# A change to a kernel

A Trainium2 kernel in raw Bass. Each change is traced through the code before it is run; then its result is given, and at the end why.

## The inputs

From the reference program:

~~~python
kernel_name = 'mk_flamingo_gated_d1_seqx_r4_c8bf11'
~~~

The reference program's inputs, by name, type and shape:

~~~text
x: float32 [4, 512, 512]
itok_BxS_13_99985: int32 [4, 512]
ctx_2048: float32 [4, 512, 512]
g_xattn: float32 [1]
g_ffn: float32 [1]
L0_ffn_ln1_w: float32 [512]
L0_ffn_ln2_w: float32 [512]
L0_ffn_Wq: float32 [512, 512]
L0_ffn_Wk: float32 [512, 512]
L0_ffn_Wv: float32 [512, 512]
L0_ffn_Wo: float32 [512, 512]
L0_ffn_A: float32 [512, 16]
L0_ffn_B: float32 [16, 2048]
L0_ffn_W_in_base: float32 [2048, 512]
L0_ffn_W_up_base: float32 [2048, 512]
L0_ffn_W_down: float32 [512, 2048]
~~~

## The kernel

This version passes the check below. Parts that the changes do not touch are left out, as marked.

~~~python
from contextlib import ExitStack
import concourse.bass as bass
from concourse import mybir
F32 = mybir.dt.float32
F32R = mybir.dt.float32r
I32 = mybir.dt.int32
ALU = mybir.AluOpType
ACT = mybir.ActivationFunctionType
AXX = mybir.AxisListType.X
P = 128
NB, S, D = 4, 512, 512
T = NB * S
DT = D // P
TT = S // P
NT = T // P
E = 4
PER_EXPERT = 25000 // E
ITEMS = T // P + E - 1
EW = DT * D
H, HD, R = 16, 32, 16
QH = P // HD
NQ = H // QH
F = 2048
NCH = F // P
CW = 2 * DT * P
LN_EPS, RMS_EPS = 1e-5, 1e-6
MASKED = -1e30
SCALE = float(HD) ** -0.5
MOD_SCALE = 0.1
HI, LO = 0, 1
Q_LO, Q_HI, K_HI, K_LO = range(4)
GATE, UP, YS, QKB, ATT = (0, 6), (3, 7), (1, 2, 4, 5), 3, 7
# ... lines 33 to 40 stand in the diff
LAST_DVE, LAST_POOL = (3, 0, 2), (1,)
POOL_ROWS = len(NORM_POOL) * (H - 1) + len(LAST_POOL)
# ... lines 43 to 50 stand in the diff
GROUP_OF = {i: g for g, items in enumerate(GROUPS) for i in items}
IC = 20
FIRST_ITEMS = TT + E - 1
# ... lines 54 to 61 stand in the diff
    with ctx:
        def sb(name, shape, dt=F32):
            return ctx.enter_context(nc.sbuf_tensor(name, shape, dt))
        def sem(name):
            return ctx.enter_context(nc.semaphore(name))
        res = nc.dram_tensor("residual", [T, D], F32).ap()
        ys = nc.dram_tensor("y_rows", [T + P, D], F32).ap()
        big = sb("big", [P, NT, D])
        xt = big[:, 0:4, :]
        hb = big[:, 4:8, :]
        flat = big[:, :, :].rearrange("p a b -> p (a b)")
        x1 = big[:, 8:12, :]
        x1f = flat[:, 4096:4096 + TT * D]
        hbf = flat[:, 2048:2048 + TT * D]
        prob = [flat[:, at:at + PACKED] for at in (4096, 4096 + PACKED, 2048)]
        vp = flat[:, 6656:6656 + TT * H * R].rearrange("p (t h r) -> p t h r", t=TT, h=H)
# ... lines 78 to 85 left out
        vp_rows = flat[:, 6656:6656 + TT * H * R].rearrange("p (t c) -> p t c", t=TT)
        wqk_v = wstage[:, :, :].rearrange("p m (d c) -> p m d c", d=DT)
        wo_raw, wv_raw = flat[:, 0:EW], flat[:, EW:2 * EW]
        braw = stream[0:R, 0, 0:F]
# ... lines 90 to 95 left out
        vw = sb("vw", [P, 2, DT, H * R], F32R)
        apad = sb("apad", [P, DT, P], F32R)
        zst = sb("zst", [96, S], F32R)
# ... lines 99 to 109 left out
        araw = sb("araw", [P, DT, R])
# ... lines 111 to 114 left out
        gather_rows = sb("gather_rows", [P, R])
        bd = sb("bd", [P, DT, QH, R])
# ... lines 117 to 150 left out
        asc = sb("asc", [P, DT, R])
# ... lines 152 to 158 left out
        rr = sb("rr", [P, 2, 4])
# ... lines 160 to 165 left out
        haT, att_low, zrow = xi[0:R, :], ysb[0:R, :], sil[0:R, :]
        turned = [{4: act_sb[:, :], 5: sil[:, :], 6: xi[:, 0:256]},
                  {4: flat[:, 3328:3840], 5: flat[:, 7680:8192], 6: flat[:, 3840:4096]}]
        bank = [ctx.enter_context(nc.psum_tensor(f"bank{k}", [P, 512], F32)) for k in range(8)]
        ids_in, small_in, a_in, wqk_in = sem("ids_in"), sem("small_in"), sem("a_in"), sem("wqk_in")
        wo_in, wv_in, b_in = sem("wo_in"), sem("wv_in"), sem("b_in")
        exp_in = [sem(f"exp_in{e}") for e in range(E)]
        exp_hi, exp_lo = sem("exp_hi"), sem("exp_lo")
        const_ok, iota_ok, bd_zero = sem("const_ok"), sem("iota_ok"), sem("bd_zero")
        pool_own, dve_own, act_own = sem("pool_own"), sem("dve_own"), sem("act_own")
        onehot_ok, ranks_ok, index_ok, items_ok = sem("onehot_ok"), sem("ranks_ok"), sem("index_ok"), sem("items_ok")
        rows_ok, place_ok, inv_ok, issued = (sem(n) for n in ("rows_ok", "place_ok", "inv_ok", "issued"))
        zeros_ok, bst_zero = sem("zeros_ok"), sem("bst_zero")
        row_in = [sem(f"row_in{k}") for k in range(NS)]
        norm_ok, xn_ok = sem("norm_ok"), sem("xn_ok")
        woa_ok, bd_ok, vw_mm, vw_hi, prep_ok = sem("woa_ok"), sem("bd_ok"), sem("vw_mm"), sem("vw_hi"), sem("prep_ok")
        tanh_ok, wqk_ok = sem("tanh_ok"), sem("wqk_ok")
        a_hi, b_hi = sem("a_hi"), sem("b_hi")
        x_turned, xt_hi, xt_lo = sem("x_turned"), sem("xt_hi"), sem("xt_lo")
        h_done, h_silu, h_gated = sem("h_done"), sem("h_silu"), sem("h_gated")
        a_turned, at_hi, at_lo = sem("a_turned"), sem("at_hi"), sem("at_lo")
        y_done, y_copied, y_stored = sem("y_done"), sem("y_copied"), sem("y_stored")
        x1_in, y_in, res_out, res_in = sem("x1_in"), sem("y_in"), sem("res_out"), sem("res_in")
        ln_ok, hb_ok, fin_ok = sem("ln_ok"), sem("hb_ok"), sem("fin_ok")
        hb_turned, ht_hi, ht_lo = sem("hb_turned"), sem("ht_hi"), sem("ht_lo")
        vp_done, vpa_ok, vpb_ok = sem("vp_done"), sem("vpa_ok"), sem("vpb_ok")
        ha_done, ha_low, ha_ok = sem("ha_done"), sem("ha_low"), sem("ha_ok")
        wq_hi, wq_lo = sem("wq_hi"), sem("wq_lo")
        qk_done, qk_hi, qk_lo = sem("qk_done"), sem("qk_hi"), sem("qk_lo")
        stk = [sem(f"stk{k}") for k in range(2)]
        rows_made = sem("rows_made")
        s_done, nb_ok, exp_ok = sem("s_done"), sem("nb_ok"), sem("exp_ok")
        pn_ok, pn_pool = sem("pn_ok"), sem("pn_pool")
        p_turned, pt_act, pt_dve, pv_done = sem("p_turned"), sem("pt_act"), sem("pt_dve"), sem("pv_done")
        at_low, at_sum, mod_ok, z_ok, zs_hi, zs_ok = (sem(n) for n in ("at_low", "at_sum", "mod_ok", "z_ok", "zs_hi", "zs_ok"))
        cg_in = [sem(f"cg_in{k}") for k in range(2)]
# ... lines 202 to 207 stand in the diff
        def prob_rows(head, qt):
            at = SCORE[qt][2]
            return prob[head % NP][:, at:at + P * (qt + 1)]
        def gu_view(cols):
            return cols.rearrange("p (m d f) -> p m d f", m=2, d=DT)
        def loads_of(b, c):
            half = c // 2
            return b * (16 * NCH // 2) + half * 16 + 16
        def ring(i):
            return big[:, RING[i % NS], :]
        def landings(i):
            return 16 * (i // NS + 1)
# ... lines 220 to 227 left out
        def _(sp):
# ... lines 229 to 260 left out
            def load_stack(b, q, j):
                g = b * NQ + q
                if j == 0:
                    sp.wait_ge(qk_lo, g * 2 + 2)
                    if q:
                        sp.wait_ge(s_done, g * (3 * QH) - 3)
                elif q == 0 and j == 1:
                    pass
                else:
                    sp.wait_ge(s_done, g * (3 * QH) + (j - 1) * 3)
# ... lines 271 to 298 left out
            def batch(b, more, first=False):
# ... lines 300 to 303 left out
                for j in range(2, QH):
# ... lines 305 to 307 left out
                for q in range(1, NQ):
                    for j in range(QH):
# ... lines 310 to 325 left out
            sp.wait_ge(y_stored, 16 * FIRST_ITEMS)
# ... lines 327 to 334 left out
            sp.wait_ge(y_stored, 16 * ITEMS)
# ... lines 336 to 339 left out
        def _(pool):
# ... lines 341 to 344 left out
            g.affine_select(out=tri[:, :], in_=ones[:, :], compare_op=ALU.is_gt, fill=0.0,
                            base=0, pattern=[[1, P]], channel_multiplier=-1).then_inc(const_ok, 1)
            g.affine_select(out=ident[:, :], in_=ident[:, :], compare_op=ALU.not_equal, fill=1.0,
                            base=0, pattern=[[-1, P]], channel_multiplier=1).then_inc(const_ok, 1)
# ... lines 349 to 359 left out
            g.affine_select(out=masks[:, S - P:S], in_=masks[:, S - P:S], compare_op=ALU.is_ge, fill=MASKED,
                            base=0, pattern=[[-1, P]], channel_multiplier=1).then_inc(const_ok, 1)
            def weights_high(b, q, which):
                pool.wait_ge(qk_done, (b * NQ + q - 1) * 2 + which + 1)
                g.tensor_copy(wqs[:, HI, which, :, :], wqk_v[:, which, :, q * P:q * P + P]).then_inc(wq_hi, 1)
            def weights_low(b, q, which):
                pool.wait_ge(wq_hi, (b * NQ + q) * 2 + which + 1)
                g.tensor_tensor(wqs[:, LO, which, :, :], wqk_v[:, which, :, q * P:q * P + P],
                                wqs[:, HI, which, :, :].bitcast(F32), ALU.subtract).then_inc(wq_lo, 1)
# ... lines 369 to 375 left out
            def scatter(i):
                pool.wait_ge(y_copied, i + 1)
                g.indirect_dma_start(ys, bass.IndirectOffsetOnAxis(ap=sidx[:, i:i + 1], axis=0),
                                     ysb[:, :], None).then_inc(y_stored, 16)
            def turn(i):
                for k in range(NS + 2 if i else NS, NS + 3):
                    if i + k < ITEMS:
# ... lines 383 to 398 left out
            g.tensor_copy(apad[:, :, 0:R], asc[:, :, :]).then_inc(pool_own, 1)
            pool.wait_ge(pool_own, 10)
            g.tensor_tensor(apad[:, :, 32:32 + R], asc[:, :, :], apad[:, :, 0:R].bitcast(F32),
                            ALU.subtract).then_inc(apad_ok, 1)
# ... lines 403 to 408 left out
                ins = g.tensor_scalar(wqk_v[:, 1, dt, :], wqk_v[:, 1, dt, :], lns[:, 0, dt:dt + 1], None, ALU.mult)
            ins.then_inc(wqk_ok, 1)
            for i in range(5 + DT, ITEMS):
                turn(i)
                if i == ITEMS - 4:
                    for which in range(2):
                        weights_low(0, 0, which)
            def normalise(n):
                pool.wait_ge(rr_ok, n + 1)
                for qt in NORM_POOL if n % H < H - 1 else LAST_POOL:
                    rows = prob_rows(n % H, qt)
                    g.tensor_scalar(rows, rows, rr[:, n % 2, qt:qt + 1], None, ALU.mult).then_inc(pn_pool, 1)
# ... lines 421 to 429 stand in the diff
                            normalise((b * NQ + q) * QH + j + 1)
# ... lines 431 to 436 stand in the diff
        @block.tensor
        def _(pe):
            def split_product(dst, lhs, rhs, tiles, start=True, stop=True, skip=False):
                n = len(PARTS) * tiles
                i = 0
                for k in range(tiles):
                    for pl, pr in PARTS:
                        mm = pe.matmul(dst, lhs(pl, k), rhs(pr, k), start=start and i == 0,
                                       stop=stop and i == n - 1, skip_group_check=skip)
                        i += 1
                return mm
            pe.wait_ge(const_ok, 2)
# ... lines 449 to 452 left out
            def out_products(ct):
                for dt in range(DT):
                    mm = pe.matmul(bank[1][:, ct * R:ct * R + R],
# ... lines 456 to 502 left out
            def second_product(w, i, first=False):
                pe.wait_ge(at_lo, i + 1)
                if not first:
                    pe.wait_ge(y_copied, i)
                split_product(bank[YB][:, :], lambda p, k: aTs[:, p, k * P:k * P + P],
                              lambda p, k: wflat[:, p, bass.ds(w + k * D, D)], DT).then_inc(y_done, 1)
            def weight_of(i):
                return pe.value_load(itab[0:1, bass.ds(i, 1)], min_val=0, max_val=(E - 1) * EW)
# ... lines 511 to 522 left out
            second_product(0, 0, first=True)
            turn_act(1)
            for i in range(2, E):
                first_product(own_expert(i), i)
                turn_x(i + 1)
                second_product((i - 1) * EW, i - 1)
                turn_act(i)
            pe.wait_ge(items_ok, 1)
            first_product(weight_of(E), E)
            turn_x(E + 1)
            second_product((E - 1) * EW, E - 1)
# ... lines 534 to 541 left out
            def item_step(i):
                first_product(weight_of(i), i)
                turn_x(i + 1)
                second_product(weight_of(i - 1), i - 1)
                turn_act(i)
            last = ITEMS - 1
            with pe.Fori(E + 1, last - 2) as i:
                item_step(i)
            for i in (last - 2, last - 1):
                item_step(i)
                if i == last - 2:
                    pe.wait_ge(prep_ok, 1)
                for dt in (0, 1) if i == last - 2 else (2, 3):
                    turn_rows(0, (dt,), FIRST_ROWS)
# ... lines 556 to 564 stand in the diff
                    pe.wait_ge(wq_lo, n * 2 + which + 1)
                    if q and to == QKB:
                        pe.wait_ge(qk_lo, n * 2 + which)
                tiles = DT if half is None else DT // 2
                at = tiles if half == 1 else 0
                mm = split_product(bank[to][:, :], lambda p, k: wqs[:, p, which, at + k, :],
                                   lambda p, k: hT[:, p, at + k, :], tiles,
# ... lines 572 to 577 stand in the diff
                mm = pe.matmul(bank[bk][:, col:col + w], stack[:, par, 0, qt * P:qt * P + P],
                               stack[:, par, 1, 0:w], start=start, stop=True, skip_group_check=True)
                if qt != 2:
                    mm.then_inc(s_done, 1)
            def scores_last(n, par, loads, first=False):
                pe.wait_ge(stk[par], loads)
                if not first:
                    pe.wait_ge(nb_ok, n * 4 - 3)
                score_rows(par, 3, True)
            def scores_middle(n, par, first=False):
                if not first:
                    pe.wait_ge(nb_ok, n * 4 - 1)
                score_rows(par, 2, True)
                score_rows(par, 0, False)
            def scores_second(n, par, first=False):
                if not first:
                    pe.wait_ge(nb_ok, n * 4)
                score_rows(par, 1, True)
            def scores(n, par, loads, first=False):
                scores_last(n, par, loads, first)
                scores_middle(n, par, first)
                scores_second(n, par, first)
# ... lines 600 to 613 left out
            def wait_probs(n):
                pe.wait_ge(pn_ok, n + 1)
                last = n % H == H - 1
                pe.wait_ge(pn_pool, n // H * POOL_ROWS + (POOL_ROWS if last else (n % H + 1) * len(NORM_POOL)))
            def stack_loads(b, head):
                return (b * (H // 2) + head // 2) * 48 + 48
            def project_part(b, head):
                q, j = head // QH, head % QH
                if q < NQ - 2:
                    project(b, q + 2, j // 2, half=j % 2)
            def low_rank_part(b, half):
                if half == 0:
                    pe.wait_ge(nb_ok, (b + 1) * H * 4)
                for k in (2 * half, 2 * half + 1):
                    for part in (HI, LO):
                        mm = pe.matmul(bank[LOW_RANK][:, :], apad[:, k, :], hT[:, part, k, :],
                                       start=k == 0 and part == HI, stop=k == DT - 1 and part == LO,
                                       skip_group_check=True)
# ... lines 632 to 639 stand in the diff
                    pe.wait_ge(cg_lo, b * NCH + 1)
                if UP_FROM <= head < UP_FROM + UP_PARTS:
# ... lines 642 to 647 stand in the diff
                def attend(kt, begin, end, quadrant):
                    bk, col, _ = TURNED[kt]
                    wide = R * min(2, H - head)
                    return pe.matmul(bank[ATT][32 * quadrant:32 * quadrant + wide, begin:end],
                                     vp_rows[:, kt, R * head:R * head + wide],
                                     turned[j % 2][bk][:, col + begin - kt * P:col + end - kt * P],
                                     start=head == 0, stop=False, skip_group_check=True)
                def attend_all():
                    if head == 0:
                        pe.wait_ge(vpa_ok, b + 1)
                        pe.wait_ge(vpb_ok, b + 1)
                    pe.wait_ge(pt_act, n * 2 + 2)
                    pe.wait_ge(pt_dve, n + 1)
                    if head < QUADRANTS:
                        for kt in range(TT):
                            mm = attend(kt, kt * P, S, (kt + head) % QUADRANTS)
                    else:
# ... lines 665 to 687 stand in the diff
            def modulate(par):
                pe.matmul(bank[GATE[par]][:, :], bchunk[:, par, :], zst[:, :], start=False,
                          stop=True).then_inc(g_done, 1)
            def up_product(par):
                split_product(bank[UP[par]][:, :], lambda p, k: wch[:, par, p, (DT + k) * P:(DT + k) * P + P],
                              lambda p, k: hT[:, p, k, :], DT).then_inc(u_done, 1)
            def up_part(par, part):
                n = DT * len(PARTS) // UP_PARTS
                for i in range(part * n, part * n + n):
                    k, (pl, pr) = i // len(PARTS), PARTS[i % len(PARTS)]
                    mm = pe.matmul(bank[UP[par]][:, :], wch[:, par, pl, (DT + k) * P:(DT + k) * P + P],
                                   hT[:, pr, k, :], start=i == 0, stop=i == DT * len(PARTS) - 1,
                                   skip_group_check=True)
                if part == UP_PARTS - 1:
# ... lines 702 to 711 left out
                n = b * NCH + c
                pe.wait_ge(gu_lo, n + 1)
                pe.wait_ge(cd_lo, n + 1)
                for tt in range(TT):
                    mm = split_product(bank[YS[tt]][:, :], lambda p, k: actr[:, par, p, tt * P:tt * P + P],
                                       lambda p, k: wch[:, par, p, CW:CW + D], 1, start=first, stop=False, skip=True)
                    if by_tile or tt == TT - 1:
                        mm.then_inc(d_done, 1)
            def values(tiles):
                for tt in tiles:
                    mm = split_product(bank[VALUES[tt // 2]][:, 256 * (tt % 2):256 * (tt % 2) + 256],
                                       lambda p, k: hT[:, p, k, tt * P:tt * P + P],
# ... lines 724 to 763 stand in the diff
                down(b, 0, 0, first=True)
                with pe.Fori(1, NCH // 2 - 1) as c2:
                    gate_up(b, c2 * 2, 0)
                    down(b, c2 * 2 - 1, 1)
                    gate_up(b, c2 * 2 + 1, 1)
                    down(b, c2 * 2, 0)
                gate_up(b, NCH - 2, 0)
                down(b, NCH - 3, 1)
                gate_up(b, NCH - 1, 1)
                if more:
                    pe.wait_ge(gu_ok, b * NCH + NCH - 1)
                    turn_rows(b + 1, (0, 1))
# ... lines 776 to 783 left out
        def _(act):
            a = nc.scalar
            def copy(dst, src):
                return a.activation(dst, src, ACT.Copy)
            def expert_high(e):
                act.wait_ge(exp_in[e], 16)
                copy(wr[:, HI, e * EW:(e + 1) * EW], expert_raw(e)).then_inc(exp_hi, 1)
            act.wait_ge(zeros_ok, 1)
            zeros = masks[0:96, 0:P]
            copy(bst[:, :].rearrange("p (k c) -> p k c", c=P),
                 zeros.unsqueeze(1).to_broadcast([96, F // P, P])).then_inc(bst_zero, 1)
            copy(zst[:, :].rearrange("p (k c) -> p k c", c=P),
                 zeros.unsqueeze(1).to_broadcast([96, S // P, P])).then_inc(zst_zero, 1)
# ... lines 797 to 800 left out
            woa = bank[1][:, 0:DT * R].rearrange("p (c r) -> p c r", c=DT)
            for h in range(QH):
                rows = slice(HD * h, HD * h + HD)
                ins = copy(bd[rows, :, h, :], woa[rows, :, :])
# ... lines 805 to 807 left out
            act.wait_ge(const_ok, 2)
# ... lines 809 to 815 left out
            def x_high(i):
# ... lines 817 to 819 left out
                copy(xTs[:, HI, :], bank[4][:, :]).then_inc(xt_hi, 1)
# ... lines 821 to 825 left out
            def act_high(i):
# ... lines 827 to 829 left out
                copy(aTs[:, HI, :], bank[6][:, :]).then_inc(at_hi, 1)
            def copy_y(i):
                act.wait_ge(y_done, i + 1)
                if i:
                    act.wait_ge(y_stored, i * 16)
                copy(ysb[:, :], bank[7][:, :]).then_inc(y_copied, 1)
# ... lines 836 to 840 left out
            def split_wqk(b, q):
                for which in range(2):
                    copy(wqs[:, HI, which, :, :], wqk_v[:, which, :, q * P:q * P + P]).then_inc(wq_hi, 1)
            def split_qk(b, q, which, at=QKB):
                n = b * NQ + q
                act.wait_ge(qk_done, n * 2 + which + 1)
                if which == 0 and q >= 2:
                    for k in range(2):
                        act.wait_ge(stk[k], (n - 1) * 96)
                copy(qk[:, q % 2, (Q_HI, K_HI)[which], :], bank[at][:, :]).then_inc(qk_hi, 1)
            def exponentials(n, head):
                par = head % 2
                for i, qt in enumerate((3, 2, 0, 1)):
                    act.wait_ge(nb_ok, n * 4 + i + 1)
                    rows = prob_rows(head, qt)
                    a.activation(rows, rows, ACT.Exp, bias=nb[:, par, qt:qt + 1], scale=-1.0,
# ... lines 857 to 864 stand in the diff
                copy(turned[j % 2][6], bank[6][:, 0:256]).then_inc(pt_act, 1)
                act.wait_ge(p_turned, n * 3 + 3)
                copy(turned[j % 2][4], bank[4][:, :]).then_inc(pt_act, 1)
            def split_gate_up(b, c, par):
                act.wait_ge(cg_in[par], loads_of(b, c))
                raw, dst = gu_view(stream[:, par, 0:CW]), gu_view(wch[:, par, HI, 0:CW])
                for dt in range(DT):
                    ins = a.activation(dst[:, :, dt, :], raw[:, :, dt, :], ACT.Copy, scale=lns[:, 1, dt:dt + 1])
                ins.then_inc(cg_hi, 1)
            def down_high(b, c, par):
                act.wait_ge(cd_in[par], loads_of(b, c))
                copy(wch[:, par, HI, CW:CW + D], stream[:, par, CW:CW + D]).then_inc(cd_hi, 1)
            def chunk_step(b, c, par, more=True, first=False):
# ... lines 878 to 883 left out
                copy(actr[:, par, HI, :], act_sb[:, :]).then_inc(gu_hi, 1)
# ... lines 885 to 890 left out
            def rows_high(b, tiles=range(DT), at=ROWS):
                for dt in tiles:
                    act.wait_ge(hb_turned, b * 4 + dt + 1)
                    copy(hT[:, HI, dt, :], bank[at[dt]][:, :]).then_inc(ht_hi, 1)
            def batch(b, more):
                split_qk(b, 0, 0, FIRST_QK[0])
                split_gate_up(b, 0, 0)
                split_qk(b, 0, 1, FIRST_QK[1])
                split_wqk(b, 1)
                split_gate_up(b, 1, 1)
                act.wait_ge(const_ok, 3)
                a.activation(warm[:, :], ones[:, 0:1], ACT.Exp).then_inc(act_own, 1)
                act.wait_ge(vp_done, b * 2 + 1)
                copy(vp[:, 0:2, :, :].rearrange("p t h r -> p (t h r)"), bank[VALUES[0]][:, :]).then_inc(vpa_ok, 1)
                act.wait_ge(res_out, (b + 1) * 16)
# ... lines 906 to 919 stand in the diff
                act.wait_ge(at_sum, b + 1)
# ... lines 921 to 928 stand in the diff
                    with act.Fori(1, NORM_AT) as c2:
                        for par in range(2):
                            chunk_step(b, c2 * 2 + par, par)
                    with act.Fori(NORM_AT, NORM_AT + 2) as c2:
                        for par in range(2):
                            chunk_step(b, c2 * 2 + par, par)
                            norm_rows(b + 1, c2 * 2 + par - 2 * NORM_AT)
                    with act.Fori(NORM_AT + 2, NCH // 2 - 1) as c2:
                        for par in range(2):
                            chunk_step(b, c2 * 2 + par, par)
                    split_wqk(b + 1, 0)
                else:
# ... lines 941 to 947 left out
            def low_rank_high(row):
                act.wait_ge(bst_zero, 1)
                act.wait_ge(b_in, 16)
                copy(bst[row:row + R, :], braw).then_inc(bst_hi, 1)
# ... lines 952 to 959 left out
            for i in range(1, ITEMS - 1):
# ... lines 961 to 968 left out
                elif i == ITEMS - 6:
                    act.wait_ge(wqk_ok, 1)
                    split_wqk(0, 0)
                elif i == ITEMS - 2:
# ... lines 973 to 975 left out
                if i + 2 < ITEMS:
                    normalise_rows(i + 2)
                if i in (ITEMS - 5, ITEMS - 4):
                    for j in (0, 1) if i == ITEMS - 5 else (2, 3):
                        norm_rows(0, j)
            last = ITEMS - 1
            rows_high(0, (2, 3), FIRST_ROWS)
            silu(last)
            copy_y(last - 1)
            act_high(last)
            copy_y(last)
# ... lines 987 to 991 left out
        def _(dve):
# ... lines 993 to 1011 left out
            dve.wait_ge(const_ok, 2)
# ... lines 1013 to 1017 left out
            link(v.tensor_tensor_scan(cum[:, :], ones[:, 0:E * NT], total, 0.0, ALU.mult, ALU.add))
# ... lines 1019 to 1024 left out
            step(v.tensor_tensor(pef, exc[:, :], before, ALU.add))
            settle()
            step(v.tensor_scalar(ki[:, :, :], kb[:, :, :], float(P - 1), None, ALU.add))
# ... lines 1028 to 1032 left out
            step(v.tensor_scalar(kf[:, 1:TT + 1, :], ki[:, :, :], 1.0, -1.0, ALU.max, ALU.add))
# ... lines 1034 to 1037 left out
            step(v.tensor_scalar(jf[:, :, :].rearrange("p e t -> p (e t)"), pin_i[:, :], -1.0, None, ALU.add))
            settle()
            step(v.tensor_tensor_scan(sums[:, :], ones[:, 0:TT * E], dk[:, :], 0.0, ALU.mult, ALU.add))
            step(v.scalar_tensor_tensor(out=rc[:, 1, :, :], in0=jf[:, :, :], scalar=-float(P), in1=pe_[:, :, :],
                                        op0=ALU.mult, op1=ALU.add))
# ... lines 1043 to 1048 left out
            step(v.tensor_tensor(je[:, :, :], jf[:, :, :], at_item[:, 1:E + 1].unsqueeze(2).to_broadcast([P, E, NT]),
                                 ALU.add))
# ... lines 1051 to 1053 left out
            link(v.tensor_reduce(rc[:, 0, :, :], reach[:, :, :, :].rearrange("p b e t -> p e t b"), AXX, ALU.add))
            link(v.tensor_tensor(rc[:, 0, :, :], rc[:, 0, :, :], je[:, :, :], ALU.add))
            link(v.tensor_tensor(rc[:, :, :, :], rc[:, :, :, :], oh[:, :, :].unsqueeze(1).to_broadcast([P, 2, E, NT]),
                                 ALU.mult))
            link(v.tensor_reduce(rct[:, :, :], rc[:, :, :, :].rearrange("p m e t -> p m t e"), AXX, ALU.add))
# ... lines 1059 to 1071 left out
            v.tensor_scalar(gidx[:, :], bank[0][:, 128:128 + IC], own_row, float(T - 1), ALU.add, ALU.min).then_inc(index_ok, 1)
            step(v.tensor_scalar(sidx[:, :], bank[0][:, 128:128 + IC], own_row, None, ALU.add))
            settle()
            link(v.tensor_reduce(wexpert[:, :], edges[:, :, :], AXX, ALU.add))
# ... lines 1076 to 1087 left out
            def root_guess(mark, done):
                mark(v.tensor_scalar(nri[:, :], slot(ARG).bitcast(I32), 1, None, ALU.arith_shift_right))
                done()
                mark(v.tensor_scalar(slot(ROOT).bitcast(I32), nri[:, :], -1.0, float(0x5F3759DF), ALU.mult, ALU.add))
                done()
            def root_step(mark, done):
# ... lines 1094 to 1097 left out
                mark(v.tensor_scalar(slot(TA), slot(TB), -0.5, 1.5, ALU.mult, ALU.add))
# ... lines 1099 to 1110 left out
            def item_factors(g):
# ... lines 1112 to 1118 left out
                step(v.tensor_scalar(arg, mvi[:, 0:n, 1], LN_EPS, None, ALU.add))
# ... lines 1120 to 1123 left out
                link(v.tensor_scalar(root.bitcast(I32), nmi[:, 0:n], -1.0, float(0x5F3759DF), ALU.mult, ALU.add))
                for k in range(3):
# ... lines 1126 to 1128 left out
                    link(v.scalar_tensor_tensor(out=to, in0=ta, scalar=1.5, in1=root, op0=ALU.add, op1=ALU.mult))
# ... lines 1130 to 1142 left out
            def low_rank_low(half):
                cols = slice(F // 2 * half, F // 2 * (half + 1))
                dve.wait_ge(bst_hi, 2)
                v.tensor_tensor(bst[64:64 + R, cols], braw[:, cols], bst[0:R, cols].bitcast(F32),
# ... lines 1147 to 1156 left out
            def qk_low(b, q, which, at=QKB):
                dve.wait_ge(qk_hi, (b * NQ + q) * 2 + which + 1)
                low(qk[:, q % 2, (Q_LO, K_LO)[which], :], bank[at][:, :], qk[:, q % 2, (Q_HI, K_HI)[which], :], qk_lo)
            def maxima(n, par):
                if n % H >= NP:
                    dve.wait_ge(p_turned, (n - NP + 1) * 3)
                for i, qts in enumerate(((3,), (2, 0), (1,))):
                    dve.wait_ge(s_done, n * 3 + i + 1)
                    for qt in qts:
                        bk, col, _ = SCORE[qt]
                        v.tensor_tensor_reduce(prob_rows(n % H, qt), bank[bk][:, col:col + P * (qt + 1)],
                                               masks[:, S - P * (qt + 1):S], -1.0, 3.0e38, ALU.add, ALU.min,
                                               nb[:, par, qt:qt + 1]).then_inc(nb_ok, 1)
            def normalise(n, par):
                dve.wait_ge(exp_ok, n * 4 + 4)
                v.reciprocal(rr[:, par, :], rs[:, par, :]).then_inc(rr_ok, 1)
                dve.wait_ge(rr_ok, n + 1)
                for qt in NORM_DVE if n % H < H - 1 else LAST_DVE:
                    rows = prob_rows(n % H, qt)
                    ins = v.tensor_scalar(rows, rows, rr[:, par, qt:qt + 1], None, ALU.mult)
                ins.then_inc(pn_ok, 1)
# ... lines 1178 to 1193 stand in the diff
                for dt in range(DT):
                    ins = v.scalar_tensor_tensor(out=dst[:, :, dt, :], in0=raw[:, :, dt, :], scalar=lns[:, 1, dt:dt + 1],
                                                 in1=high[:, :, dt, :].bitcast(F32), op0=ALU.mult, op1=ALU.subtract)
                v.tensor_copy(bchunk[:, par, :], bst[:, bass.ds(c * P, P)].bitcast(F32)).then_inc(cg_lo, 1)
            def down_low(b, c, par):
                dve.wait_ge(cd_hi, b * NCH + c + 1)
                low(wch[:, par, LO, CW:CW + D], stream[:, par, CW:CW + D], wch[:, par, HI, CW:CW + D], cd_lo)
            def chunk_step(b, c, par, more=True, first=False):
                n = b * NCH + c
                if not first:
                    down_low(b, c, par)
                dve.wait_ge(g_silu, n + 1)
# ... lines 1206 to 1212 left out
            def x1_tile(b, j):
# ... lines 1214 to 1217 left out
                v.scalar_tensor_tensor(out=rows, in0=hbf[:, bass.ds(j * D, D)], scalar=tg[:, 0:1], in1=rows,
                                       op0=ALU.mult, op1=ALU.add).then_inc(ln_own, 1)
                dve.wait_ge(ln_own, b * K_LN + j * 2 + 1)
                v.bn_stats(st[:, bass.ds(j * 6, 6)], rows).then_inc(ln_own, 1)
            def norm_factors(b, half):
# ... lines 1223 to 1230 left out
                if half == 0:
                    aggregate(TT, mark, done)
                    mark(v.tensor_scalar(slot(ARG, TT), var, LN_EPS, None, ALU.add))
                    done()
                    mark(v.scalar_tensor_tensor(out=slot(ARG, TT, TT), in0=slot(ARG, TT), scalar=RMS_EPS, in1=var,
                                                op0=ALU.mult, op1=ALU.add))
# ... lines 1237 to 1249 left out
                mark(v.tensor_scalar(slot(SM, TT), slot(T1, TT), 1.0, None, ALU.add))
# ... lines 1251 to 1253 left out
            def residual(b, j):
# ... lines 1255 to 1257 left out
                v.tensor_scalar(rows, rows, factor, term, ALU.mult, ALU.add).then_inc(ln_own, 1)
            def rows_low(b, tiles=range(DT), at=ROWS):
                for dt in tiles:
                    dve.wait_ge(ht_hi, b * 4 + dt + 1)
                    low(hT[:, LO, dt, :], bank[at[dt]][:, :], hT[:, HI, dt, :], ht_lo)
            def batch(b, more):
                for which in range(2):
                    qk_low(b, 0, which, FIRST_QK[which])
                gate_up_low(b, 0, 0)
                dve.wait_ge(res_out, (b + 1) * 16)
                maxima(b * H, 0)
                gate_up_low(b, 1, 1)
                normalise(b * H, 0)
                qk_low(b, 1, 0)
                maxima(b * H + 1, 1)
                qk_low(b, 1, 1, SECOND_K)
# ... lines 1274 to 1286 stand in the diff
                dve.wait_ge(zs_hi, b + 1)
                low(zst[32:32 + R, :], zrow, zst[0:R, :], zs_ok)
                for par in range(2):
                    chunk_step(b, par, par, first=True)
                if more:
                    with dve.Fori(1, 1 + TT // 2) as c2:
                        for par in range(2):
                            chunk_step(b, c2 * 2 + par, par)
                            x1_tile(b + 1, c2 * 2 + par - 2)
                    for par in range(2):
                        chunk_step(b, 2 + TT + par, par)
                        norm_factors(b + 1, par)
# ... lines 1299 to 1316 left out
                for tt in range(TT):
                    if not more:
                        dve.wait_ge(d_done, (b + 1) * NCH + tt)
                    ins = v.scalar_tensor_tensor(out=xt[:, tt, :], in0=bank[YS[tt]][:, :], scalar=tg[:, 1:2],
                                                 in1=xt[:, tt, :], op0=ALU.mult, op1=ALU.add)
# ... lines 1322 to 1338 left out
            for i in range(1, ITEMS - 1):
# ... lines 1340 to 1377 left out
                elif i == 5:
                    v.tensor_reduce(gather_rows[:, :],
                                    ident[:, :].rearrange("p (k r) -> p r k", k=QUADRANTS)[:, 0:R, :], AXX,
                                    ALU.add).then_inc(rows_made, 1)
# ... lines 1382 to 1388 left out
                elif i == ITEMS - 2:
                    rows_low(0, (0, 1), FIRST_ROWS)
            rows_low(0, (2, 3), FIRST_ROWS)
            last = ITEMS - 1
            gated(last)
            act_low(last)
            dve.wait_ge(y_done, ITEMS)
# ... lines 1396 to 1398 left out
def kernel(x, itok_BxS_13_99985, ctx_2048, g_xattn, g_ffn, L0_ffn_ln1_w, L0_ffn_ln2_w, L0_ffn_Wq, L0_ffn_Wk,
# ... lines 1400 to 1412 left out
    arrays = {
# ... lines 1414 to 1417 left out
        "amat": c(by_row(L0_ffn_A).reshape(P, DT, R)),
# ... lines 1419 to 1431 left out
~~~

## The check

Each version is built for the chip and then run in the instruction-level simulator with its race detector on. The run must end, and the outputs must be finite and agree with the reference within bounds. A version can fail by a data race, a semaphore race, a deadlock, NaN or inf, wrong values, a read of memory that it has not written, or a refusal by the build. The simulator fills memory that was never written with NaN and refuses most reads of bytes that still belong to an earlier tile.

## Change 1, to the kernel above

~~~diff
--- before.py
+++ after.py
@@ -33,8 +33,8 @@
 SCORE = {3: (0, 0, 0), 2: (1, 0, 512), 0: (1, 384, 896), 1: (2, 0, 1024)}
 ROWS = (0, 3, 6, 7)
 FIRST_ROWS = (0, 1, 2, 3)
-FIRST_QK = (6, 3)
-VALUES, SECOND_K, LOW_RANK, SUM = (6, 7), 5, 2, 1
+FIRST_QK = (3, 6)
+VALUES, SECOND_K, LOW_RANK, SUM = (4, 7), 5, 2, 1
 TURNED = {0: (4, 0, 0), 1: (5, 0, 512), 3: (5, 384, 896), 2: (6, 0, 1024)}
 PACKED, NP = 1280, 3
 NORM_DVE, NORM_POOL = (3, 0), (1, 2)
@@ -43,8 +43,9 @@
 TURN_ORDER = (2, 1, 3, 0)
 QUADRANTS = 4
 PIECES = ((0, 320, 512, 1), (2, 256, 512, 3), (0, 0, 320, 0), (1, 128, 448, 2), (3, 384, 512, 1), (1, 448, 512, 3))
-COPY_AT = {(0, 2): (2, 0), (1, 0): (2, 1), (1, 2): (3, 0), (2, 0): (3, 1)}
-WEIGHTS_AT = {(0, 0): (2, 1), (0, 2): (3, 0), (1, 0): (3, 1)}
+COPY_AT = {(0, 0): (2, 0), (0, 2): (2, 1), (1, 0): (3, 0), (1, 2): (3, 1)}
+WEIGHTS_AT = {(0, 1): (3, 0), (0, 3): (3, 1)}
+AHEAD = 4
 RING = (12, 13, 14, 15, 0, 1, 2, 3)
 NS = len(RING)
 GROUPS = ((0,), (1, 2), (3, 4), (5, 6), (7, 8, 9), (10, 11, 12, 13), (14, 15, 16, 17, 18))
@@ -54,8 +55,9 @@
 OC_PARTS = 4
 K_LN = 2 * TT + (13 + 12) + TT
 NORM_AT = 4
-UP_PARTS, UP_FROM = 4, 9
+UP_PARTS, UP_FROM = 4, 8
 LOW_RANK_FROM = H - 3
+GATE_FROM = H - 3
 PARTS = ((HI, HI), (LO, HI), (HI, LO))
 def build(nc, x, ids, wexp, wov, amat, bmat, ln, gates, wqk, wmlp, out):
     ctx = ExitStack()
@@ -202,6 +204,7 @@
         cd_in = [sem(f"cd_in{k}") for k in range(2)]
         cg_hi, cg_lo, cd_hi, cd_lo = (sem(n) for n in ("cg_hi", "cg_lo", "cd_hi", "cd_lo"))
         apad_ok, bst_ok, rr_ok, ln_own = (sem(n) for n in ("apad_ok", "bst_ok", "rr_ok", "ln_own"))
+        zs_copy = sem("zs_copy")
         bst_hi, zst_zero = sem("bst_hi"), sem("zst_zero")
         g_done, u_done, g_silu, gu_ok, gu_hi, gu_lo = (sem(n) for n in ("g_done", "u_done", "g_silu", "gu_ok", "gu_hi", "gu_lo"))
         d_done, fin_out, out_in = sem("d_done"), sem("fin_out"), sem("out_in")
@@ -421,9 +424,11 @@
             for b in range(NB):
                 for which in range(2):
                     weights_low(b, 1, which)
-                normalise(b * H)
                 weights_high(b, 2, 0)
                 weights_low(b, 2, 0)
+                normalise(b * H)
+                weights_high(b, 2, 1)
+                weights_low(b, 2, 1)
                 for q in range(NQ):
                     for j in range(QH):
                         if q < NQ - 1 or j < QH - 1:
@@ -431,6 +436,9 @@
                         if (q, j) in WEIGHTS_AT:
                             weights_high(b, *WEIGHTS_AT[q, j])
                             weights_low(b, *WEIGHTS_AT[q, j])
+                pool.wait_ge(z_ok, b + 1)
+                pool.wait_ge(zst_zero, 1)
+                g.tensor_copy(zst[64:64 + R, :], zrow).then_inc(zs_copy, 1)
                 if b < NB - 1:
                     for which in range(2):
                         weights_low(b + 1, 0, which)
@@ -556,9 +564,6 @@
             first_product(weight_of(last), last)
             second_product(weight_of(last - 1), last - 1)
             turn_act(last)
-            second_product(weight_of(last), last)
-            pe.wait_ge(apad_ok, 1)
-            pe.wait_ge(const_ok, 3)
             def project(b, q, which, to=QKB, half=None):
                 n = b * NQ + q
                 if half != 1:
@@ -572,6 +577,11 @@
                                    start=half != 1, stop=half != 0, skip=half is not None)
                 if half != 0:
                     mm.then_inc(qk_done, 1)
+            pe.wait_ge(ht_lo, DT)
+            project(0, 0, 0, FIRST_QK[0])
+            second_product(weight_of(last), last)
+            pe.wait_ge(apad_ok, 1)
+            pe.wait_ge(const_ok, 3)
             def score_rows(par, qt, start):
                 bk, col, _ = SCORE[qt]
                 w = P * (qt + 1)
@@ -632,8 +642,8 @@
                 if half == 1:
                     mm.then_inc(ha_done, 1)
             def filling(b, head):
-                if head < H - 1:
-                    project_part(b, head + 1)
+                if head < QH * 2 - 2:
+                    project_part(b, head + 2)
                 if head == UP_FROM:
                     pe.wait_ge(qk_lo, (b + 1) * (NQ * 2))
                     pe.wait_ge(cg_hi, b * NCH + 1)
@@ -642,6 +652,10 @@
                     up_part(0, head - UP_FROM)
                 elif LOW_RANK_FROM <= head < H - 1:
                     low_rank_part(b, head - LOW_RANK_FROM)
+                if GATE_FROM <= head < H - 1:
+                    if head == GATE_FROM:
+                        pe.wait_ge(nb_ok, (b + 1) * H * 4)
+                    gate_part(0, (head - GATE_FROM) * 4, (head - GATE_FROM) * 4 + 4)
             def head_step(b, q, j):
                 n = (b * NQ + q) * QH + j
                 head, other = q * QH + j, (j + 1) % 2
@@ -665,23 +679,22 @@
                         for piece in PIECES:
                             mm = attend(*piece)
                     mm.then_inc(pv_done, 1)
-                if head < H - 3:
-                    scores(n + 3, other, stack_loads(b, head + 3))
-                if head >= QH * 2 - 1:
+                if head < H - AHEAD:
+                    scores(n + AHEAD, j % 2, stack_loads(b, head + AHEAD))
+                if UP_FROM <= head < UP_FROM + UP_PARTS:
                     filling(b, head)
                 attend_all()
                 if head < H - 1:
                     wait_probs(n + 1)
                     for kt in TURN_ORDER:
                         turn_tiles(n + 1, other, kt)
-                if head < QH * 2 - 1:
+                if not UP_FROM <= head < UP_FROM + UP_PARTS:
                     filling(b, head)
             def gate_product(par):
                 split_product(bank[GATE[par]][:, :], lambda p, k: wch[:, par, p, k * P:k * P + P],
                               lambda p, k: hT[:, p, k, :], DT, stop=False)
-            def gate_part(par, part):
-                n = DT * len(PARTS) // 2
-                for i in range(part * n, part * n + n):
+            def gate_part(par, begin, end):
+                for i in range(begin, end):
                     k, (pl, pr) = i // len(PARTS), PARTS[i % len(PARTS)]
                     pe.matmul(bank[GATE[par]][:, :], wch[:, par, pl, k * P:k * P + P], hT[:, pr, k, :],
                               start=i == 0, stop=False)
@@ -724,40 +737,43 @@
                                        lambda p, k: vw[:, p, k, :], DT)
                 mm.then_inc(vp_done, 1)
             def batch(b, more):
-                pe.wait_ge(ht_lo, b * 4 + 4)
-                project(b, 0, 0, FIRST_QK[0])
-                pe.wait_ge(y_copied, ITEMS)
+                if b:
+                    pe.wait_ge(ht_lo, b * 4 + 4)
+                    project(b, 0, 0, FIRST_QK[0])
                 project(b, 0, 1, FIRST_QK[1])
                 pe.wait_ge(fin_out, b + 1)
-                pe.wait_ge(qk_lo, b * (NQ * 2) + 1)
                 values((0, 1))
                 project(b, 1, 0)
                 scores(b * H, 0, stack_loads(b, 0), first=True)
                 project(b, 1, 1, SECOND_K)
                 scores(b * H + 1, 1, stack_loads(b, 1))
+                if b == 0:
+                    pe.wait_ge(y_copied, ITEMS)
                 values((2, 3))
                 scores(b * H + 2, 0, stack_loads(b, 2))
+                project_part(b, 0)
                 wait_probs(b * H)
-                pe.wait_ge(vpa_ok, b + 1)
                 turn_tiles(b * H, 0, 2, first=True)
                 pe.wait_ge(qk_lo, b * (NQ * 2) + 4)
                 turn_tiles(b * H, 0, 1, first=True)
                 turn_tiles(b * H, 0, 3, first=True)
+                pe.wait_ge(vpa_ok, b + 1)
                 turn_tiles(b * H, 0, 0, first=True)
-                project_part(b, 0)
+                scores(b * H + 3, 1, stack_loads(b, 3))
+                project_part(b, 1)
                 for q in range(NQ):
                     for j in range(QH):
                         head_step(b, q, j)
                 pe.wait_ge(nb_ok, (b + 1) * H * 4)
-                gate_part(0, 0)
                 pe.wait_ge(at_low, b + 1)
                 pe.wait_ge(rows_made, 1)
                 pe.matmul(bank[SUM][0:R, :], gather_rows[:, :], ysb[:, :], start=True, stop=True).then_inc(at_sum, 1)
-                gate_part(0, 1)
+                gate_part(0, 8, DT * len(PARTS))
                 pe.wait_ge(cg_hi, b * NCH + 2)
                 pe.wait_ge(cg_lo, b * NCH + 2)
                 up_product(1)
                 pe.wait_ge(zs_ok, b + 1)
+                pe.wait_ge(zs_copy, b + 1)
                 modulate(0)
                 gate_product(1)
                 modulate(1)
@@ -857,8 +873,9 @@
                                  accum_out=rs[:, par, qt:qt + 1]).then_inc(exp_ok, 1)
             def head_step(b, q, j):
                 n = (b * NQ + q) * QH + j
-                if q < NQ - 1 or j < QH - 1:
-                    exponentials(n + 1, q * QH + j + 1)
+                head = q * QH + j
+                if head < H - 2:
+                    exponentials(n + 2, head + 2)
                 if (q, j) in COPY_AT:
                     split_qk(b, *COPY_AT[q, j])
                 act.wait_ge(p_turned, n * 3 + 1)
@@ -906,14 +923,16 @@
                 exponentials(b * H, 0)
                 split_qk(b, 1, 0)
                 split_qk(b, 1, 1, SECOND_K)
+                exponentials(b * H + 1, 1)
                 for q in range(NQ):
                     for j in range(QH):
+                        if q == NQ - 1 and j == QH - 1:
+                            act.wait_ge(ha_done, b + 1)
+                            act.wait_ge(y_stored, 16 * ITEMS)
+                            copy(att_low, bank[LOW_RANK][32:32 + R, :]).then_inc(ha_low, 1)
                         head_step(b, q, j)
                 for par in range(2):
                     down_high(b, par, par)
-                act.wait_ge(ha_done, b + 1)
-                act.wait_ge(y_stored, 16 * ITEMS)
-                copy(att_low, bank[LOW_RANK][32:32 + R, :]).then_inc(ha_low, 1)
                 act.wait_ge(pv_done, (b + 1) * H)
                 act.wait_ge(ha_ok, b + 1)
                 copy(ysb[:, :], bank[ATT][:, :]).then_inc(at_low, 1)
@@ -921,8 +940,7 @@
                 a.activation(att_low, bank[SUM][0:R, :], ACT.Tanh).then_inc(mod_ok, 1)
                 act.wait_ge(z_ok, b + 1)
                 act.wait_ge(zst_zero, 1)
-                copy(zst[0:R, :], zrow)
-                copy(zst[64:64 + R, :], zrow).then_inc(zs_hi, 1)
+                copy(zst[0:R, :], zrow).then_inc(zs_hi, 1)
                 for par in range(2):
                     chunk_step(b, par, par, first=True)
                 if more:
@@ -1178,16 +1196,17 @@
             def head_step(b, q, j):
                 head = q * QH + j
                 n = b * H + head
-                if head < H - 1:
-                    normalise(n + 1, (j + 1) % 2)
-                if head == 0:
-                    maxima(n + 2, 0)
+                if head < H - 3:
+                    maxima(n + 3, (j + 1) % 2)
+                if head < H - 2:
+                    normalise(n + 2, j % 2)
+                if head == H - 1:
+                    dve.wait_ge(ha_low, b + 1)
+                    v.tensor_tensor(haT, bank[LOW_RANK][0:R, :], att_low, ALU.add).then_inc(ha_ok, 1)
                 if (q, j) in COPY_AT:
                     qk_low(b, *COPY_AT[q, j])
                 dve.wait_ge(p_turned, n * 3 + 2)
                 v.tensor_copy(turned[j % 2][5], bank[5][:, :]).then_inc(pt_dve, 1)
-                if head < H - 3:
-                    maxima(n + 3, (j + 1) % 2)
             def gate_up_low(b, c, par):
                 dve.wait_ge(cg_hi, b * NCH + c + 1)
                 raw, high, dst = (gu_view(t) for t in (stream[:, par, 0:CW], wch[:, par, HI, 0:CW], wch[:, par, LO, 0:CW]))
@@ -1274,13 +1293,13 @@
                 dve.wait_ge(vp_done, b * 2 + 2)
                 v.tensor_copy(vp[:, 2:4, :, :].rearrange("p t h r -> p (t h r)"),
                               bank[VALUES[1]][:, :]).then_inc(vpb_ok, 1)
+                maxima(b * H + 2, 0)
+                normalise(b * H + 1, 1)
                 for q in range(NQ):
                     for j in range(QH):
                         head_step(b, q, j)
                 for par in range(2):
                     down_low(b, par, par)
-                dve.wait_ge(ha_low, b + 1)
-                v.tensor_tensor(haT, bank[LOW_RANK][0:R, :], att_low, ALU.add).then_inc(ha_ok, 1)
                 dve.wait_ge(mod_ok, b + 1)
                 v.scalar_tensor_tensor(out=zrow, in0=att_low, scalar=MOD_SCALE, in1=haT,
                                        op0=ALU.mult, op1=ALU.mult).then_inc(z_ok, 1)
~~~

### Trace

1. Hunks in order.
- FIRST_QK becomes (3, 6), VALUES (4, 7); COPY_AT, WEIGHTS_AT, AHEAD = 4, UP_FROM = 8 and GATE_FROM = 13 move work between heads.
- New semaphore `zs_copy`.
- Pool: the order of weights and `normalise` changes, and Pool now writes `zst[64:80]`.
- PE: the first projection moves ahead of the last `second_product`; fill order, scores four heads ahead, and `gate_part(par, begin, end)` over bank 0; batch prologue reordered.
- ACT: exponentials two heads ahead, `att_low` copied before head 15, one `zst` copy dropped.
- DVE: `maxima(n + 3)` comes first, `normalise(n + 2)` next (buffers `nb`, `rs`, `rr`, `prob`), `haT` at head 15.

2. Banks in the prologue. Is bank 3 free for `project(0, 0, 0, 3)`? FIRST_ROWS uses banks 0 to 3, and `pe.wait_ge(ht_lo, DT)` covers the DVE reads. Bank 6 for K follows `second_product(last)`, which waits `at_lo`, the reader of bank 6. `project(b, 1, 0)` into bank 3 waits `qk_lo` for 2, so both first reads are past. Bank 7 for values 2 and 3 follows `y_copied` ITEMS. Turning into bank 6 comes after that same `qk_lo` 2, bank 5 after `qk_lo` 4, and bank 4 after `vpa_ok`. These close.

3. Projections. Parts 0 and 1 run before the head loop, so `qk_done` reaches 5, and `split_qk(b, 2, 0)` at ACT head 0 is satisfied. Its `stk` wait of (2-1)*96 asks for the loads of heads 0 to 3; head 3's load needs `s_done` 6, from scores(1). Parts 2 and 3 run in filling(0) and filling(1), giving `qk_done` 6, which ACT head 2 and Pool `weights_high(3, 1)` at head 3 use. Part 7 runs at filling(5), and `split_qk(3, 1)` is at head 6. PE head 8 waits `qk_lo` 8, supplied by DVE head 6. No cycle appears.

4. Scores lead. PE head n issues scores(n+4), waiting `nb_ok` up to (n+4)*4, from maxima(n+3) in DVE head n. That one waits `p_turned` (n+1)*3, the turn of head n, made in PE head n-1. For n = 0 the turn is in the prologue; for n = 11, scores(15) needs maxima(14), which needs turn 11, made in PE head 10. The lead is live. Prologue scores(3) needs maxima(2), placed before the DVE loop and free of a turn wait since 2 < NP.

5. Does maxima(n+3) overwrite `nb[:, (n+1)%2]` while ACT still reads it? normalise(n+1), in DVE head n-1 (or the prologue), waits `exp_ok` (n+1)*4+4 first. Ordered. `rs` is written by exponentials(n+2) after maxima(n+2), which follows normalise(n) on the in-order DVE queue; its semaphore carries that order.

6. Tail operands. `haT` is in `xi` and overlaps `turned[0][6]` of head 14. DVE writes it after `ha_low`, itself after `ha_done`, which PE signals in filling(14), after `attend_all` of head 14. Matmuls complete in program order by the Trainium skill's TensorE page, so this is closed. Bank 0 for the gate parts waits `nb_ok` 64; the ranges 0–4, 4–8, 8–12 give all 12 products. Pool's `zst` copy is SBUF to SBUF after `z_ok`, and PE waits `zs_copy`: legal and ordered.

7. Does anything protect `rr[:, n % 2, :]`? The writer is
`v.reciprocal(rr[:, par, :], rs[:, par, :]).then_inc(rr_ok, 1)`; Pool reads
`rr[:, n % 2, qt:qt + 1]` after `rr_ok` n+1. DVE never waits `pn_pool` itself; where this code has protection ahead of the reciprocal, it comes through a turn, because PE `wait_probs(n)` waits `pn_pool` before turning head n.
- Head 0: maxima(3) waits `p_turned` 3, hence Pool's normalise(0), before normalise(2) rewrites slot 0.
- Head 6: maxima(9) waits 21, the turn of head 6, before normalise(8).
- Head 12: maxima(15) waits 39, the turn of head 12, before normalise(14).
- Head 13: `if head < H - 3` is 13 < 13, false, so no maxima and no wait. `if head < H - 2` is 13 < 14, true, so normalise(15) rewrites `rr[:, 1, :]`, used by Pool for head 13.

8. Is head 13's Pool read ordered another way? normalise(15) waits only `exp_ok` 64. That comes from exponentials(15) in ACT head 13, which wait `nb_ok` 61 to 64, made by maxima(15) in DVE head 12 behind `p_turned` 39. The preceding ACT head 12 waits at most `p_turned` 39, and DVE head 12 ends on `p_turned` 38. scores(15) is issued in PE head 11, before PE reaches `wait_probs(13)` in head 12. Any wait on `pv_done` for `turned` reuse could concern only heads already attended. None of these passes through `pn_pool` of head 13. Pool's normalise(13) starts after `rr_ok` 14 and reads `rr[:, 1, 1:2]` and `rr[:, 1, 2:3]`; the reciprocal for head 15 writes those same bytes with nothing after that read to hold it.

9. In the version before, normalise(15) stood in DVE head 14, after head 13's wait on `p_turned` 13*3+2, which implies Pool had finished head 13. The move to head 13 loses exactly that wait. The same cross-engine access repeats in each batch. At the next batch start, normalise(16) follows head 15's turn waits and is clean.

10. Weighing: no deadlock, refusal or unwritten read follows from the printed lines. The unordered Pool read of `rr` for head 13 against the DVE reciprocal for head 15 is a missing order on every schedule, even where timing leaves the values right. The race detector is expected to stop on it in the first batch. Omitted lines contain parts of the ACT step, but its waits concern turned buffers.

Verdict before the run: it fails with a data race (chance of passing: 9 in 100).

### Result

The version failed with a data race.

~~~text
RaceCondition: Single-core race (core 0)
WRITE(rr) without proper synchronization with prior op READ(rr) which is Pool instruction #112, but this WRITE is only synchronized with Pool instructions through #111.
Prior Instruction I-826 :  PL TensorScalarPtr wait:S[rr_ok]>=14 out=[dt.float32@big_set+6400:[[8192, 128], [1, 256]]] in=[dt.float32@big_set+6400:[[8192, 128], [1, 256]], dt.float32@rr_set+5:[[8, 128], [1, 1]]] op0=AluOpType.mult reverse0=False op1=AluOpType.bypass reverse1=False apply_transpose=False is_tensor_scalar_addr=False is_scalar_tensor_tensor=False is_tensor_tensor_scan=False negate_second_output=False  update:S[pn_pool]++1
Current Instruction I-8260 : DVE Reciprocal wait:S[exp_ok]>=64 out=[dt.float32@rr_set+4:[[8, 128], [1, 4]]] in=[dt.float32@rs_set+4:[[8, 128], [1, 4]]]  update:S[rr_ok]++1
~~~

## Trying a fix

Steps 7 to 9 found this. I-8260, waiting `exp_ok` 64, is head 15's reciprocal into `rr[:, 1, :]`; I-826, Pool instruction #112, waiting `rr_ok` 14, reads word 5 of it for head 13. DVE head 13 must wait for turn 13 before `normalise(n + 2, j % 2)`.

~~~diff
--- before.py
+++ after.py
@@ -1200,4 +1200,5 @@
                     maxima(n + 3, (j + 1) % 2)
                 if head < H - 2:
+                    dve.wait_ge(p_turned, n * 3 + 1)
                     normalise(n + 2, j % 2)
                 if head == H - 1:
~~~

The first turn of head 13 follows `wait_probs(13)`, which counts 28 Pool rows in the batch, so the reciprocal comes after both reads of `rr`. In heads 0 to 12 `maxima` already waits for more. PE makes turn 13 in its head 12, from probabilities that DVE scaled in head 11, so no cycle arises. The moved tail work, first reached now, could still hide a second fault; a pass is likely. Chance of passing: 85 in 100.

The patched version passed the check.

The pass confirms that the turn of head 13 carries the missing order; the patched version was not run on a chip. The patch cures the fault. The body of `turn_tiles` is left out; that it raises `p_turned` three times a head is inferred from the printed waits on `p_turned`. The try's "must wait for turn 13" is too strict: a wait in batch `b` for `pn_pool` at `b * POOL_ROWS + 28` would also put the reciprocal after both Pool reads. In heads 0 to 12 its wait is redundant; a guard for `head == H - 3` would do. It gives up running head 15's `normalise` ahead of turn 13. One slip in the cause: "reads word 5 of it" counts from the start of `rr`; within `rr[:, 1, :]` it is the second of four.

## Why change 1 failed

A slot of `rr` may be rewritten only after both engines that scale rows by it have finished reading. The overview skill page states that engines run in parallel and synchronise only through semaphores, so on a chip Pool could scale head 13's rows by head 15's reciprocals; harm there was not run. Before the change, head 13's closing `p_turned` wait stood ahead of this reciprocal.

The trace in hindsight. The forecast before the run was right. Steps 7 and 8 decided it, and step 9's account of the old place recounts correctly.

Step 10 is false in "Omitted lines contain parts of the ACT step": `exponentials` and the ACT `head_step` are printed whole, part in the kernel and part in the diff, and their waits are `nb_ok`, `p_turned` and those of `split_qk`. Its "its waits concern turned buffers" is false too, since the waits on `nb_ok` and those of `split_qk` do not concern `turned`.

The patched version's pass supports the steps that closed on deadlock, banks and `zst`, in the simulator only.

To carry over. When a step that overwrites a shared buffer is moved ahead of a wait that held the overwrite back until another engine's read was done, find on every trip another wait that still does so. Check the last trips too, where a guard may drop the neighbouring call that makes that wait on the other trips.
